# A change to a kernel

A Trainium2 kernel in raw Bass. Each change is traced through the code before it is run; then its result is given, and at the end why.

## The inputs

From the reference program:

~~~python
kernel_name = 'mk_conv_preact_d4_conv_nhwc128_r2_d8515e'
~~~

The reference program's inputs, by name, type and shape:

~~~text
x: float32 [1, 256, 256, 64]
L0_conv_Wa1: float32 [64, 16]
L0_conv_ba1: float32 [16]
L0_conv_Wa2: float32 [64, 16]
L0_conv_ba2: float32 [16]
L0_conv_Wb1: float32 [64, 16]
L0_conv_bb1: float32 [16]
L0_conv_Wb2: float32 [64, 16]
L0_conv_bb2: float32 [16]
L0_conv_ln2_g: float32 [16]
L0_conv_ln2_b: float32 [16]
L0_conv_Wg: float32 [64, 64]
L0_conv_bg: float32 [64]
L0_conv_Wz: float32 [16, 64]
L0_conv_bz: float32 [64]
L1_conv_mask: float32 [1, 256, 256]
L1_conv_pi_w: float32 [64, 64]
L1_conv_gi_w: float32 [64, 64]
L1_conv_pi_b: float32 [64]
L1_conv_gi_b: float32 [64]
L1_conv_po_w: float32 [64, 32]
L1_conv_go_w: float32 [64, 32]
L1_conv_po_b: float32 [64]
L1_conv_go_b: float32 [64]
L1_conv_ni_w: float32 [64]
L1_conv_ni_b: float32 [64]
L1_conv_no_w: float32 [32]
L1_conv_no_b: float32 [32]
L2_conv_norm_in_w: float32 [64]
L2_conv_norm_in_b: float32 [64]
L2_conv_g_in_w: float32 [128, 64]
L2_conv_p_in_w: float32 [128, 64]
L2_conv_g_out_w: float32 [64, 64]
L2_conv_norm_out_w: float32 [64]
L2_conv_norm_out_b: float32 [64]
L2_conv_p_out_w: float32 [64, 64]
L3_conv_src_mask: float32 [1, 256]
L3_conv_norm_scale: float32 [64]
L3_conv_norm_bias: float32 [64]
L3_conv_W_left: float32 [64, 64]
L3_conv_b_left: float32 [64]
L3_conv_W_right: float32 [64, 64]
L3_conv_b_right: float32 [64]
L3_conv_W_lgate: float32 [64, 64]
L3_conv_b_lgate: float32 [64]
L3_conv_W_rgate: float32 [64, 64]
L3_conv_b_rgate: float32 [64]
L3_conv_W_ogate: float32 [64, 64]
L3_conv_b_ogate: float32 [64]
L3_conv_out_norm_scale: float32 [64]
L3_conv_out_norm_bias: float32 [64]
L3_conv_W_out: float32 [64, 64]
L3_conv_b_out: float32 [64]
~~~

## The kernel

This version passes the check below. Parts that the changes do not touch are left out, as marked.

~~~python
from contextlib import ExitStack
import numpy as np
import concourse.bass as bass
from concourse import mybir
F32 = mybir.dt.float32
BF16 = mybir.dt.bfloat16
ALU = mybir.AluOpType
ACT = mybir.ActivationFunctionType
ds = bass.ds
P = 128
N = 256
C = 64
HALF = N * N // 2
T = 512
# ... lines 15 to 18 left out
SB = 5
# ... lines 20 to 25 left out
SEL_IN, SEL_ROW, SEL_4 = 0, 4 * SB, 4 * SB + 32
NSEL = SEL_4 + 4 * P
K_ALL = K_SEL + NSEL
def constants():
    k = np.zeros((P, K_ALL), np.float32)
    row = np.arange(P)
    k[:, K_ID:K_ID + P] = np.eye(P)
    for at, n in ((K_C64, 64), (K_C32, 32), (K_C16, 16)):
        k[:, at:at + P] = np.eye(P) - (row[:, None] // n == row[None] // n) / n
    k[:, K_GRP:K_GRP + P] = (row[:, None] % C // 2 == row[None] % C // 2) / 4
    for part in range(3):
        k[row, K_SUM + 6 * (SB - 1) + 2 * part + row // C] = 1 / C
    for part in range(2):
        k[:, K_LATER + part] = row % 32 % 6 // 2 > part
    for t in range(NT):
        if SQUARED_ON_VECTOR(t // 2):
            first = 64 * (t % 2) + 32 * (t % 4 // 2) + 6 * (t // 4 % SB)
            k[first:first + 6, K_UNSHIFT + t // 4 // SB] = 1
# ... lines 44 to 50 left out
    for part in range(3):
        k[32 * part + row[0:32], K_SEL + SEL_ROW + row[0:32]] = 1
        for unit in range(4):
            for q in range(4):
                for h in range(2):
                    col = K_SEL + SEL_4 + unit * P + 32 * q + 16 * h
# ... lines 57 to 63 left out
class Steps:
    def __init__(self, sem):
        self.sem, self.n = sem, 0
# ... lines 67 to 76 left out
SLOT = {name: n for n, name in enumerate(WEIGHTS)}
# ... lines 78 to 82 left out
VEC = {name: n for n, name in enumerate(VECTORS)}
# ... lines 84 to 90 left out
BIAS = {name: n for n, (name, _, _) in enumerate(FOLDED)}
STACKED = ["g2", "p2", "g3", "p3"]
class Core:
    def __init__(self, nc, ctx, ins, out):
        self.nc, self.ins, self.out = nc, ins, out
        self.spent = []
        def sb(name, shape, dt=F32):
            return ctx.enter_context(nc.sbuf_tensor(name, shape, dt))
        self.xT = sb("xT", [P, HALF])
        self.w = sb("w", [P, len(WEIGHTS), P])
        self.ident = sb("ident", [P, P])
        self.c64 = sb("c64", [P, P])
        self.grp = sb("grp", [P, P])
        self.summer = sb("summer", [P, WIN])
        self.cols = sb("cols", [P, 9])
        self.sel = sb("sel", [P, NSEL], BF16)
# ... lines 107 to 113 stand in the diff
        self.first_tile, self.tile_stats = flat[:, 2 * NT + 6:2 * NT + 12], flat[:, 2 * NT + 12:]
        self.shift = self.fold[:, 12:13]
        self.counted_on_vector = {0: list(range(3, NT, 3)), 1: list(range(3, NT, 4)), 2: []}
        self.work = sb("work", [P, 15872])
        self.banks = ctx.enter_context(nc.psum_tensor("banks", [P, 8, T], F32))
        self.bank = [self.banks[:, n, :] for n in range(8)]
        self.hid_d = {0: nc.dram_tensor("hidden0", (2, VP, 2, 32, T), F32).ap(),
                      1: nc.dram_tensor("hidden1", (2, VP, 2, C, T), F32).ap(),
                      2: nc.dram_tensor("hidden_rows", (2, VP, 2, P, T), F32).ap()}
        self.hid_d[3] = self.hid_d[2]
        self.products = {nq: nc.dram_tensor(f"products{nq}", (2, VP, 2, C // nq, T), F32).ap() for nq in (1, 2, 4)}
        self.gate_d = nc.dram_tensor("gate_rows", (P, PITCH), F32).ap()
    def two_banks(self, first):
# ... lines 127 to 143 stand in the diff
        words = n if dt == F32 else (n + 1) // 2
        ap = self.work[:, at:at + words]
        if dt != F32:
            ap = ap.bitcast(dt)
        if len(shape) == 2:
            ap = ap.rearrange("p (a b) -> p a b", a=shape[0])
        if len(shape) == 3:
            ap = ap.rearrange("p (a b c) -> p a b c", a=shape[0], b=shape[1])
        assert at + words <= self.work.shape[1], (shape, at)
        return ap, at + words
    def sems(self, phase, names):
        if not self.spent or self.spent[-1][0] != phase:
            if len(self.spent) >= 2:
                for s in self.spent[-2][1]:
                    self.nc.gpsimd.sem_clear(s)
            if len(self.spent) >= 3:
                for s in self.spent[-3][1]:
                    self.nc.release_semaphore(s)
            self.spent.append((phase, []))
        found = [self.nc.alloc_semaphore(f"{phase}_{n}") for n in names.split()]
        self.spent[-1][1].extend(found)
        return found
def weight_layout(ins):
    w = np.zeros((P, len(RAW), P), np.float32)
    def put(name, r, c, block):
        w[r:r + block.shape[0], SLOT[name], c:c + block.shape[1]] = block
    for h in range(2):
        for s in range(2):
            for k, ab in enumerate("ab"):
                put("w12", h * C, s * 64 + h * 32 + k * 16, ins[f"L0_conv_W{ab}{s + 1}"])
        put("wg", h * C, h * C, ins["L0_conv_Wg"])
        for q in range(4):
            put(f"wz{q}", q * 32 + h * 16, h * C, ins["L0_conv_Wz"])
        for name in ("gi", "pi"):
            put(name, h * C, h * C, ins[f"L1_conv_{name}_w"].T)
        for name in ("po", "go"):
            for q in range(2):
                put(f"{name}{q}", q * 64 + h * 32, h * C, ins[f"L1_conv_{name}_w"].T)
        for name, raw, at in (("g2", "g_in_w", 0), ("p2", "p_in_w", 0), ("go2", "g_out_w", h * C),
                              ("pout", "p_out_w", h * C)):
            put(name, h * C, at, ins[f"L2_conv_{raw}"].T)
        for name, raw, at in (("g3", "lgate", 0), ("g3", "rgate", C), ("p3", "left", 0), ("p3", "right", C),
                              ("go3", "ogate", h * C), ("wout", "out", h * C)):
            put(name, h * C, at, ins[f"L3_conv_W_{raw}"])
    return w
def vector_layout(ins):
    v = np.zeros((P, len(VECTORS)), np.float32)
    for s in range(2):
        for h in range(2):
            for k, ab in enumerate("ab"):
                v[s * 64 + h * 32 + k * 16:s * 64 + h * 32 + k * 16 + 16, VEC["b12"]] = ins[f"L0_conv_b{ab}{s + 1}"]
    layer = {**dict.fromkeys(VECTORS[1:5], "L0"), **dict.fromkeys(VECTORS[5:13], "L1"),
             **dict.fromkeys(VECTORS[13:17], "L2"), **dict.fromkeys(VECTORS[17:], "L3")}
    for name, l in layer.items():
        sides = {"b_gates": ("b_lgate", "b_rgate"), "b_values": ("b_left", "b_right")}.get(name, (name,))
        raw = np.concatenate([ins[f"{l}_conv_{side}"] for side in sides])
        v[:, VEC[name]] = np.tile(raw, P // raw.shape[0])
    return v
def begin(core):
    nc, ins, bank = core.nc, core.ins, core.bank
    KC, BUFS, BANKS, PAIRED = 16, 3, 6, 6
    LOADS, PER = N // KC, KC // 4
    AT_ZC, AT_BIAS, AT_SCALE, AT_CUTS, AT_CUTS_KEPT = 16, 20, 24, 32, 34
    x = ins["x"].rearrange("a (v h r) (n k) c -> h (a n) v r (k c)", h=2, r=4, k=KC)
    xin, at = core.area([BUFS, 2 * KC * C], 0)
    xpix, at = core.area([PAIRED, T], at)
    consts, at = core.area([K_ALL], at)
    zc_t, at = core.area([P], at)
# ... lines 212 to 214 left out
    def columns(names, first=0, last=None):
        at = SLOT[names[0]]
        return core.w[:, at + first:at + (last or len(names)), :].rearrange("p n m -> p (n m)")
    cuts = [(n, a, min(a + 4, len(f[0]))) for n, f in enumerate(FOLDS) for a in range(0, len(f[0]), 4)]
    cut_bank = lambda n: bank[BANKS + n % 2][:, 0:(cuts[n][2] - cuts[n][1]) * P]
    with ExitStack() as ctx:
        (ident_in, weights_in, paired, turned, counted, kept, zc_made, bias_mm, zc_mm, scaled, bias_sb, placed, placed_p, centred,
         cut_kept) = core.sems("begin", "ident_in weights_in paired turned counted kept zc_made bias_mm zc_mm scaled bias_sb "
                               "placed placed_p centred cut_kept")
        landed = core.sems("begin", "in0 in1 in2")
        block = ctx.enter_context(nc.Block())
        @block.sync
        def _(sp):
            sp.dma_start(consts[:, K_ID:K_ID + P], ins["constants"][:, K_ID:K_ID + P]).then_inc(ident_in, 16)
            for i in range(LOADS):
                at_least(sp, paired, PER * (i - BUFS + 1))
                for h in range(2):
                    sp.dma_start(xin[:, i % BUFS, h * KC * C:(h + 1) * KC * C], x[h, i]).then_inc(landed[i % BUFS], 16)
        @block.tensor
        def _(pe):
            def turn(t):
                pe.wait_ge(paired, t + 1)
                at_least(pe, kept, t - BANKS + 1)
                for k in range(4):
                    mm = pe.transpose(bank[t % BANKS][:, k * P:(k + 1) * P], xpix[:, t % PAIRED, k * P:k * P + P],
                                      consts[:, K_ID:K_ID + P])
                mm.then_inc(turned, 1)
            def biases():
                pe.wait_ge(weights_in, 48)
                for n, (name, _, shift) in enumerate(FOLDED):
                    rows = slice(0, C if name in STACKED else P)
                    mm = pe.matmul(bank[BANKS][:, n:n + 1], w(name)[rows, :], col(shift)[rows, :], start=True, stop=True)
                mm.then_inc(bias_mm, 1)
                pe.wait_ge(zc_made, 1)
                pe.transpose(bank[BANKS + 1][:, 0:P], zc_t, consts[:, K_ID:K_ID + P]).then_inc(zc_mm, 1)
            def cut(n):
                f, first, last = cuts[n]
# ... lines 252 to 258 left out
                pe.matmul(cut_bank(n), consts[:, centre:centre + P], columns(names, first, last), start=True,
# ... lines 260 to 268 left out
        def _(dve):
            def scale():
# ... lines 271 to 273 left out
                for n, (name, b, _) in enumerate(FOLDED):
                    if b:
                        made = dve.tensor_tensor(core.bias[:, n:n + 1], bank[BANKS][:, n:n + 1], col(b), ALU.add)
                    else:
                        made = dve.tensor_copy(core.bias[:, n:n + 1], bank[BANKS][:, n:n + 1])
                    made.then_inc(bias_sb, 1)
# ... lines 280 to 291 left out
        def _(act):
# ... lines 293 to 295 left out
            def keep_cut(n):
                f, first, last = cuts[n]
                act.wait_ge(centred, n + 1)
                nc.scalar.copy(columns(FOLDS[f][0], first, last), cut_bank(n)).then_inc(cut_kept, 1)
# ... lines 300 to 306 left out
        def _(pool):
# ... lines 308 to 323 left out
def fold_group_norm(core):
    nc, bank = core.nc, core.bank
    f = core.fold
    mean_var, gmean, dev, spread, gvar, r, b = (f[:, 0:2], f[:, 2:3], f[:, 3:4], f[:, 4:5], f[:, 5:6], f[:, 6:7], f[:, 7:8])
    b12, bg = f[:, 8:9], f[:, 9:10]
    w = lambda name: core.w[:, SLOT[name], :]
    with ExitStack() as ctx:
        dve_s, pe_s, pow_s = core.sems("fold0", "dve pe pow")
        block = ctx.enter_context(nc.Block())
        @block.vector
        def _(dve):
# ... lines 335 to 353 left out
        def _(pool):
            pool.wait_ge(dve_s, 5)
            pool.tensor_tensor(r, gvar, core.cols[:, 2:3], ALU.pow).then_inc(pow_s, 1)
        @block.tensor
        def _(pe):
# ... lines 359 to 361 left out
            pe.matmul(bank[1][:, 0:1], core.grp[:, :], spread, start=True, stop=True).then_inc(pe_s, 1)
# ... lines 363 to 366 left out
def project0(core, b12):
    nc, bank, xT = core.nc, core.bank, core.xT
    PAIRS, RING, OUT = NT // 2, 4, 3
    first, at = core.area([RING, T], 0)
    prod, at = core.area([RING, T], at)
    hid, at = core.area([OUT, 2, T], at)
# ... lines 373 to 376 left out
    with ExitStack() as ctx:
        biased, mm, one, two, act_s = core.sems("proj0", "biased mm one two act")
        stored = core.sems("proj0", "st0 st1 st2")
        block = ctx.enter_context(nc.Block())
        @block.tensor
        def _(pe):
            for p in range(PAIRS):
                at_least(pe, two, p - RING + 1)
                for s in range(2):
                    for k, side in enumerate(sides):
                        t = tile(p, k)
                        made = pe.matmul(bank[2 * (p % RING) + s][side, :], wst[:, sides[s]], xT[:, t * T:t * T + T],
                                         start=True, stop=True)
                    made.then_inc(mm, 1)
        @block.scalar
        def _(act):
            def factor(p):
                if p == 0:
                    act.wait_ge(biased, 4)
                act.wait_ge(mm, 2 * p + 1)
                at_least(act, two, p - RING + 1)
                nc.scalar.activation(first[:, p % RING, :], bank[2 * (p % RING)][:, :], ACT.Identity,
                                     bias=b_of[0]).then_inc(one, 1)
            def sigmoid(p):
# ... lines 401 to 403 left out
                nc.scalar.activation(hid[:, p // 2 % OUT, p % 2, :], prod[:, p % RING, :], ACT.Sigmoid).then_inc(act_s, 1)
# ... lines 405 to 410 left out
        def _(dve):
# ... lines 412 to 415 left out
            for p in range(PAIRS):
                dve.wait_ge(mm, 2 * p + 2)
                dve.wait_ge(one, p + 1)
                at_least(dve, act_s, p - RING + 1)
                dve.scalar_tensor_tensor(out=prod[:, p % RING, :], in0=bank[2 * (p % RING) + 1][:, :], scalar=b_of[1],
                                         in1=first[:, p % RING, :], op0=ALU.add, op1=ALU.mult).then_inc(two, 1)
        @block.sync
        def _(sp):
# ... lines 424 to 428 left out
class GroupNorm:
    def __init__(self, core, layer, phase, names, sums_w):
        f = core.fold
        self.core, self.layer, self.names, self.sums_w = core, layer, names, sums_w
        self.mean_var, self.gmean, self.dev, self.spread, self.gvar, self.r = (f[:, 0:2], f[:, 2:3], f[:, 3:4], f[:, 4:5],
                                                                               f[:, 5:6], f[:, 6:7])
        self.shifts, self.twice_mean = f[:, 7:9], f[:, 9:10]
        self.mean_shifts, self.unshift = f[:, 16:18], f[:, 18:22]
        (self.steps, self.mean_in, self.gmean_in, self.spread_in, self.var_in, self.rooted, self.mm, self.weighed,
         self.shifts_in, self.scaled, self.shifted) = core.sems(
            phase, "steps mean_in gmean_in spread_in var_in rooted mm weighed shifts_in scaled shifted")
    def on_vector(self, dve):
        core, step = self.core, Steps(self.steps)
        mean, var = self.mean_var[:, 0:1], self.mean_var[:, 1:2]
        on_vector = core.counted_on_vector[self.layer - 1]
        def then(ins):
            step.done(ins)
            step.wait(dve)
        then(dve.tensor_reduce(core.total, core.tile_sums, axis=mybir.AxisListType.X, op=ALU.add))
# ... lines 448 to 459 left out
        then(dve.scalar_tensor_tensor(out=self.spread, in0=self.dev, scalar=-1.0, in1=self.dev, op0=ALU.mult, op1=ALU.mult))
        then(dve.scalar_tensor_tensor(out=var, in0=core.total[:, 1:2], scalar=1.0 / HALF, in1=self.spread,
                                      op0=ALU.mult, op1=ALU.add))
        dve.wait_ge(self.mm, 1)
# ... lines 464 to 468 left out
        dve.wait_ge(self.mm, 2)
        dve.tensor_scalar(self.gvar, core.bank[1][:, 0:1], 0.0, core.cols[:, 0:1], ALU.max, ALU.add).then_inc(self.var_in, 1)
        dve.wait_ge(self.rooted, 1)
# ... lines 472 to 483 left out
        dve.wait_ge(self.mm, 3)
        dve.tensor_tensor(self.mean_shifts, self.shifts, core.bank[6][:, 0:2], ALU.subtract).then_inc(self.shifted, 1)
        dve.wait_ge(self.shifted, 1)
        dve.tensor_scalar(self.unshift, core.cols[:, 5:9], self.mean_shifts[:, 1:2], None, ALU.mult).then_inc(self.shifted, 1)
    def on_pool(self, pool):
        pool.wait_ge(self.var_in, 1)
        pool.tensor_tensor(self.r, self.gvar, self.core.cols[:, 2:3], ALU.pow).then_inc(self.rooted, 1)
    def on_tensor(self, pe):
        core = self.core
        pe.wait_ge(self.mean_in, 1)
        pe.matmul(core.bank[0][:, 0:1], core.grp[:, :], self.mean_var[:, 0:1], start=True, stop=True).then_inc(self.mm, 1)
        pe.wait_ge(self.spread_in, 1)
        pe.matmul(core.bank[1][:, 0:1], core.grp[:, :], self.spread, start=True, stop=True).then_inc(self.mm, 1)
        pe.wait_ge(self.shifts_in, 1)
        pe.matmul(core.bank[6][:, 0:2], core.c64[:, :], self.shifts, start=True, stop=True).then_inc(self.mm, 1)
def project(core, layer, gate_w, value_w, ogate_w):
    nc, bank, xT = core.nc, core.bank, core.xT
    stacked = ogate_w is not None
    NG = 3 if stacked else 1
    PAIRS = NT // 2
    H, RP, SLOTS = 4, 3, 8
    STAT, MEAN = [bank[2], bank[3], bank[6], bank[7]], [bank[4], bank[5], bank[0], bank[1]]
    SETS_OF_ROOTS = len(STAT)
    FAC = bank[2:4]
    AT_VB = 6 if stacked else 0
    GB = [bank[4], bank[5], bank[0], bank[1]] if stacked else bank[4:6]
    VB = bank[6:8] if stacked else [bank[0], bank[1], bank[6], bank[7]]
    sq, _ = core.area([SLOTS, 2 * T], 0)
    h, at = core.area([H, T], 0)
    res, at = core.area([RP, NG, 2 * T], at)
    mean_sq, at = core.area([2, T], max(at, 2 * SLOTS * T))
    sd, at = core.area([2, T], at)
    rec, at = core.area([T], at)
    high, at = core.area([2, T], at, BF16)
    parts, at = core.area([SETS_OF_ROOTS, T], at, BF16)
    sums_w, at = core.area([2, WIN], at)
# ... lines 520 to 531 left out
        at = 64 * (q % 2) + 32 * (q // 2)
# ... lines 533 to 537 left out
    with ExitStack() as ctx:
        norm = GroupNorm(core, layer, f"proj{layer}", [n for n in (gate_w, value_w, ogate_w) if n], sums_w)
        (sq_a, sq_v, sum_mm, mean_sb, var_sb, sd_sb, rec_sb, split, fac_mm, h_sb, gate_mm, val_mm, gate_sb,
         val_sb) = core.sems(f"proj{layer}", "sq_a sq_v sum_mm mean_sb var_sb sd_sb rec_sb split fac_mm h_sb gate_mm "
                             "val_mm gate_sb val_sb")
        stored = core.sems(f"proj{layer}", "st0 st1 st2")
        block = ctx.enter_context(nc.Block())
        @block.tensor
        def _(pe):
            def two_tiles(outs, weights, movings, made):
                for out, x, first, second in ((outs[0], movings[0], lower, upper), (outs[1], movings[1], upper, lower)):
                    pe.matmul(out[first, :], weights[lower, lower], x[lower, :], start=True, stop=True)
                    pe.matmul(out[second, :], weights[upper, upper], x[upper, :], start=True,
                              stop=True).then_inc(made, 1)
            def one_half(out, name, t, half, made):
                rows = halves[half]
                for side in halves:
                    mm = pe.matmul(out[side, :], w(name)[rows, side], h[rows, t % H, :], start=True, stop=True)
                mm.then_inc(made, 1)
            def sums(s, banks, kind, moving):
                for q in range(4):
                    window = 6 * (SB - 1 - s % SB)
                    mm = pe.matmul(banks[s // SB][quadrant(q), :], sums_w[:, kind, window:window + 32], moving(q),
                                   start=(s % SB == 0), stop=(s == last_step(s // SB)))
                return mm
            def statistics(s):
# ... lines 564 to 570 left out
                sums(s, STAT, 1, lambda q: sq[:, (2 * s + q // 2) % SLOTS, q % 2 * T:q % 2 * T + T]).then_inc(sum_mm, 1)
            def factors(t):
                if t >= NT:
                    return
                x = t // 4 // SB
                if t % (4 * SB) == 0:
                    pe.wait_ge(split, 4 * x + 4)
                if t == 0:
                    pe.wait_ge(var_sb, 4)
                at_least(pe, h_sb, t)
                for n in range(2):
                    first = SEL_IN + 2 * (SB * (t % 4 // 2) + t // 4 % SB)
                    for h, side in enumerate(halves):
                        one = core.sel[halves[n], first + h:first + h + 1].broadcast_to([C, C])
                        mm = pe.matmul(FAC[n][side, :], one, parts[halves[n], x, :], start=True, stop=True)
                    mm.then_inc(fac_mm, 1)
# ... lines 587 to 636 left out
        def _(act):
# ... lines 638 to 653 left out
            def sigmoid(n, name, t, column):
                act.wait_ge(gate_mm, n + 1)
                nc.scalar.activation(result(t, column), GB[n % 4][:, :], ACT.Sigmoid, bias=bias(name)).then_inc(gate_sb, 1)
            def two_sigmoids(n, name, u, column, count):
                act.wait_ge(gate_mm, n + 2)
                first = (4, 0)[n % 4 // 2] if stacked else 4
# ... lines 660 to 693 left out
        def _(pool):
            norm.on_pool(pool)
            for x in range(SETS_OF_ROOTS):
                rest = sd[:, x % 2, :]
                pool.wait_ge(rec_sb, x + 1)
                pool.tensor_scalar(high[:, 0, :], rec, later[0], None, ALU.mult).then_inc(split, 1)
                pool.wait_ge(split, 4 * x + 1)
                pool.tensor_tensor(rest, rec, high[:, 0, :], ALU.subtract).then_inc(split, 1)
                pool.wait_ge(split, 4 * x + 2)
                pool.tensor_scalar(high[:, 1, :], rest, later[1], None, ALU.mult).then_inc(split, 1)
                pool.wait_ge(split, 4 * x + 3)
                pool.tensor_tensor(parts[:, x, :], rest, high[:, 1, :], ALU.subtract).then_inc(split, 1)
        @block.vector
        def _(dve):
# ... lines 708 to 714 left out
            def variance(x):
                dve.wait_ge(mean_sb, x + 1)
                at_least(dve, split, 4 * (x - 1))
                var = sd[:, x % 2, :]
# ... lines 719 to 721 left out
                dve.tensor_scalar(var, var, 0.0, None, ALU.max).then_inc(var_sb, 1)
# ... lines 723 to 726 left out
            def two_normed(u):
                if u >= PAIRS:
                    return
                dve.wait_ge(fac_mm, 2 * u + 2)
# ... lines 731 to 738 left out
            def normed(t):
                if t >= NT:
                    return
                dve.wait_ge(fac_mm, t + 1)
# ... lines 743 to 747 left out
                dve.scalar_tensor_tensor(out=h[:, t % H, :], in0=xT[:, t * T:t * T + T], scalar=norm.gmean,
                                         in1=FAC[t % 2][:, :], op0=ALU.subtract, op1=ALU.mult).then_inc(h_sb, 1)
# ... lines 750 to 762 left out
            dve.wait_ge(norm.steps, 1)
# ... lines 764 to 796 left out
        def _(sp):
# ... lines 798 to 802 left out
            def store(u):
# ... lines 804 to 813 left out
                else:
                    sp.dma_start(core.gate_d[:, at:at + 2 * T], res[:, s, 0, :]).then_inc(stored[s], 16)
                sp.wait_ge(val_sb, 4 * u + 4)
                for half in range(2):
                    sp.dma_start(core.hid_d[layer][:, u, half].rearrange("w c x -> c w x"),
                                 res[:, s, half + 1, :].rearrange("c (w x) -> c w x", w=2)).then_inc(stored[s], 16)
# ... lines 820 to 822 left out
def mix(core, layer, channels, offsets, turned, turns, cz, rows_out, mask, mask_t, sums):
# ... lines 824 to 826 left out
    SINGLES, RING = 4, 4
    OUT = {0: 3, 1: 2, 2: 3, 3: 4}[layer]
    X = 2 * N
# ... lines 830 to 832 left out
    zs, at = core.area([2 * OUT, X], (2 if mask is None else 4) * X)
    ab, at = core.area([4 * RING, X], at)
    sq, at = core.area([2, X], at)
    if turned:
        tt, at = core.area([4, X], at)
    if row_mask:
        columns_mask, at = core.area([N], at)
# ... lines 840 to 842 left out
    TB = [[bank[0], bank[1]], [bank[2], bank[3]]]
    ZB = [bank[4], bank[5]]
    MB = bank[6]
# ... lines 846 to 848 left out
    def source(o, c, n):
        first = offsets[c >= turned][o] + (c - turned if c >= turned else c)
        return image[:, :, :, first:first + n, :].rearrange("w v h m x -> (v h) w (m x)")
    with ExitStack() as ctx:
        (mask_in, mask_mm, mask_sb, masked_a, masked_b, turn_mm, ta_sb, tb_sb, z_mm, z_sb, sq_sb, s1_sb, s2_sb, begun,
         shifted) = core.sems(f"mix{layer}", "mask_in mask_mm mask_sb masked_a masked_b turn_mm ta_sb tb_sb z_mm z_sb "
                              "sq_sb s1_sb s2_sb begun shifted")
        single = core.sems(f"mix{layer}", " ".join(f"single{c}" for c in range(SINGLES)))
        landed = core.sems(f"mix{layer}", " ".join(f"in{n}" for n in range(RING)))
        stored = core.sems(f"mix{layer}", " ".join(f"st{n}" for n in range(OUT)))
        t_sb = (ta_sb, tb_sb)
        block = ctx.enter_context(nc.Block())
        def places(o, c, n):
            first = o * 2 * RING + c % (2 * RING)
# ... lines 863 to 881 left out
        def _(sp):
# ... lines 883 to 902 left out
        def _(pe):
            def ready(c, o):
# ... lines 905 to 914 left out
            def turn(c):
                for o in range(2):
                    if turns_of(c)[o]:
                        ready(c, o)
                        at_least(pe, t_sb[o], c - 1)
                        x = loaded(o, c).rearrange("p (h k) -> p h k", h=2)
                        for kk in range(2):
                            for r in range(2):
                                mm = pe.transpose(TB[o][c % 2][:, kk * N + r * P:kk * N + r * P + P],
                                                  x[:, r, inner(kk, c)], core.ident[:, :])
                        mm.then_inc(turn_mm, 1)
            def product(c):
                for o in range(2):
                    if turns_of(c)[o]:
                        pe.wait_ge(t_sb[o], c + 1)
                    else:
                        ready(c, o)
                at_least(pe, sq_sb, c - 1)
                a, x = operand(0, c), operand(1, c)
                for r in range(2):
                    for kk in range(2):
                        mm = pe.matmul(ZB[c % 2][:, r * N:r * N + N], a[:, kk, rows_of(r, c)], x[:, kk, :],
                                       start=(kk == 0), stop=(kk == 1))
                mm.then_inc(z_mm, 1)
            if layer == 1:
                pe.wait_ge(mask_in, 16)
                for kk in range(2):
                    for r in range(2):
                        mm = pe.transpose(MB[:, kk * N + r * P:kk * N + r * P + P], mask[:, r, kk * P:kk * P + P],
                                          core.ident[:, :])
                mm.then_inc(mask_mm, 1)
# ... lines 946 to 951 left out
        def _(act):
            def turned_a(c):
                if turns_of(c)[0] and not masked_turn:
                    act.wait_ge(turn_mm, nturn * c + 1)
                    at_least(act, z_mm, c - 1)
                    nc.scalar.copy(turned_to(0, c), TB[0][c % 2][:, :]).then_inc(ta_sb, 1)
            def out(c):
# ... lines 959 to 962 left out
                nc.scalar.copy(zs[:, c % (2 * OUT), :], ZB[c % 2][:, :]).then_inc(z_sb, 1)
# ... lines 964 to 968 left out
            if layer == 1:
                act.dma_start(mask, core.ins["L1_conv_mask"].rearrange("a (p e) k -> p (a e) k", e=2)).then_inc(mask_in, 16)
            if layer == 3:
                m = core.ins["L3_conv_src_mask"]
                act.dma_start(mcol, m.rearrange("a (p e) -> p (a e)", e=2)).then_inc(mask_in, 16)
                act.dma_start(columns_mask, m.broadcast_to([P, N])).then_inc(mask_in, 16)
# ... lines 975 to 985 left out
        def _(dve):
            flat_mask = mask.rearrange("p h k -> p (h k)") if mask is not None else None
            def masked(c):
                if masked_load(c):
                    wait_loaded(dve, c)
                    for o, made in enumerate((masked_a, masked_b)):
                        dve.tensor_tensor(loaded(o, c), loaded(o, c), flat_mask, ALU.mult).then_inc(made, 1)
# ... lines 993 to 997 left out
            def turned_b(c):
                for o in range(2):
# ... lines 1000 to 1007 left out
                    if masked_turn:
                        made = dve.tensor_tensor(to, turned_bank, blocks(mask_t), ALU.mult)
                    else:
                        made = dve.tensor_copy(to, turned_bank)
                    made.then_inc(t_sb[o], 1)
            def summed(c):
                dve.wait_ge(z_sb, c + 1)
                if c == 0:
                    dve.tensor_reduce(shift, zs[:, 0, :], axis=mybir.AxisListType.X, op=ALU.add).then_inc(shifted, 1)
                    dve.wait_ge(shifted, 1)
                    dve.tensor_scalar(shift, shift, -1.0 / X, None, ALU.mult).then_inc(shifted, 1)
# ... lines 1019 to 1029 left out
            if layer == 3:
                dve.wait_ge(mask_in, 32)
                dve.tensor_tensor(msq, mcol, mcol, ALU.mult).then_inc(mask_sb, 1)
                for k in range(2):
                    dve.tensor_scalar(mask[:, k, :], columns_mask, mcol[:, k:k + 1], None, ALU.mult).then_inc(mask_sb, 1)
                dve.wait_ge(mask_sb, 1)
            dve.wait_ge(begun, 2)
            for c in range(2):
                masked(c)
            for c in range(channels):
                if c + 2 < channels:
                    masked(c + 2)
                turned_b(c)
                if c:
                    summed(c - 1)
            summed(channels - 1)
    return [(s, 16 * len(range(n, PAIRS, OUT))) for n, s in enumerate(stored)]
class Roots:
    def __init__(self, core, layer, cz, mask, sums, spread, at):
        X = 2 * N
        self.core, self.layer, self.cz, self.spread = core, layer, cz, spread
        self.s1, self.s2 = sums
        self.mask = mask.rearrange("p h k -> p (h k)")
        self.root, at = core.area([X], at)
# ... lines 1054 to 1061 stand in the diff
        core.nc.scalar.activation(self.root, self.s1, ACT.Square, scale=1.0 / self.cz,
                                  bias=core.fold[:, 11:12]).then_inc(self.squared, 1)
# ... lines 1064 to 1074 stand in the diff
        def then(ins):
            step.done(ins)
            step.wait(dve)
        dve.memset(self.spread[96:128, :, :], 0.0).then_inc(self.first, 1)
        dve.wait_ge(self.squared, 1)
# ... lines 1080 to 1088 stand in the diff
            then(dve.tensor_tensor(rec, rec, self.mask, ALU.mult))
        dve.tensor_copy(three[:, 0, :], rec).then_inc(self.split, 1)
        dve.wait_ge(self.split, 1)
        then(dve.tensor_tensor(var, rec, three[:, 0, :], ALU.subtract))
# ... lines 1093 to 1107 stand in the diff
    UNITS, IN, RING, LAG = NT // nq, 3, 4, 4
    per_quadrant = UNITS // 4
    out_w = {0: [f"wz{q}" for q in range(4)], 1: ["po0", "po1"], 2: ["pout"]}[layer]
    stored_gate = layer == 2
    counts_on_vector = core.counted_on_vector[layer]
    FAC, GB, OB = bank[0:2], bank[2:4], bank[4:8]
    term, at = core.area([RING, T], 0)
    z, at = core.area([IN, 2, T], 4 * T)
    gate, at = core.area([IN, 2, T] if stored_gate else [RING, T], at)
    spread, at = core.area([4, T], at, BF16)
    squares, at = core.area([2, T], at)
# ... lines 1119 to 1122 left out
    tile = lambda t: 2 * nq * (t // nq // 2) + t // nq % 2 + 2 * (t % nq)
    columns = lambda t: xT[:, tile(t) * T:tile(t) * T + T]
    own_rows = lambda q: slice(q * 2 * cz, (q + 1) * 2 * cz)
    with ExitStack() as ctx:
        roots = Roots(core, layer, cz, mask, sums, spread, at)
        fac_mm, zn_sb, gate_mm, gate_sb, out_mm, term_sb, x_sb, shifted, sq_sb, counted = core.sems(
            f"last{layer}", "fac_mm zn_sb gate_mm gate_sb out_mm term_sb x_sb shifted sq_sb counted")
        landed = core.sems(f"last{layer}", "in0 in1 in2")
        gates_in = core.sems(f"last{layer}", "gate0 gate1 gate2")
        block = ctx.enter_context(nc.Block())
        @block.sync
        def _(sp):
# ... lines 1135 to 1142 left out
            for i in range(UNITS // 2):
                b = i % IN
                at_least(sp, out_mm, 2 * nq * (i - IN + 1))
                sp.dma_start(z[:, b, :, :], core.products_of(nq, i)).then_inc(landed[b], 16)
                if stored_gate and i >= IN:
                    sp.wait_ge(term_sb, 2 * (i - IN + 1))
                    load_gates(i)
        @block.tensor
        def _(pe):
            def factor(s):
# ... lines 1153 to 1159 stand in the diff
            def gate_product(t, weights, moving):
                at_least(pe, gate_sb, t - 1)
                pe.matmul(GB[t % 2][:, :], weights, moving, start=True, stop=True).then_inc(gate_mm, 1)
            def out_product(t, moving):
                at_least(pe, term_sb, t - 3)
                r = own_rows(t % nq)
                pe.matmul(OB[t % 4][:, :], w(out_w[t % nq])[r, :], moving[r, :], start=True, stop=True).then_inc(out_mm, 1)
            def unit(s):
                tiles = range(nq * s, nq * s + nq)
# ... lines 1169 to 1173 left out
                if layer == 1:
                    for t in tiles:
                        r = own_rows(t % nq)
                        gate_product(t, w(f"go{t % nq}")[r, :], moving[r, :])
                for t in tiles:
                    out_product(t, moving)
# ... lines 1180 to 1188 stand in the diff
            def gated(t):
                act.wait_ge(gate_mm, t + 1)
                at_least(act, term_sb, t - RING + 1)
                nc.scalar.activation(gate[:, t % RING, :], GB[t % 2][:, :], ACT.Sigmoid, bias=gate_b).then_inc(gate_sb, 1)
            def square_sum(t):
# ... lines 1194 to 1201 left out
                nc.scalar.activation(squares[:, n % 2, :], columns(t), ACT.Square, bias=core.shift,
                                     accum_out=core.tile_sums[:, 1, t:t + 1]).then_inc(sq_sb, 1)
            roots.on_scalar(act)
            for t in range(NT + LAG):
                if t < NT and not stored_gate:
# ... lines 1207 to 1212 stand in the diff
                pool.wait_ge(term_sb, t + 1)
                pool.tensor_tensor(columns(t), columns(t), term[:, t % RING, :], ALU.add).then_inc(x_sb, 1)
        @block.vector
        def _(dve):
            def first_shift():
# ... lines 1218 to 1228 left out
            def normed(s):
# ... lines 1230 to 1234 left out
                dve.wait_ge(fac_mm, s + 1)
                dve.tensor_tensor(zt, FAC[s % 2][:, :], zt, ALU.mult).then_inc(zn_sb, 1)
            def gate_of(t):
                if not stored_gate:
                    dve.wait_ge(gate_sb, t + 1)
                    return gate[:, t % RING, :]
                if t % 2 == 0:
                    dve.wait_ge(gates_in[t // 2 % IN], 16 * (t // 2 // IN) + 16)
                return gate[:, t // 2 % IN, t % 2, :]
# ... lines 1244 to 1249 stand in the diff
                    gt = gate_of(t)
                    dve.wait_ge(out_mm, t + 1)
                    at_least(dve, x_sb, t - RING + 1)
                    dve.scalar_tensor_tensor(out=term[:, t % RING, :], in0=OB[t % 4][:, :], scalar=out_b, in1=gt,
                                             op0=ALU.add, op1=ALU.mult,
# ... lines 1255 to 1261 left out
def finish_out(core, mask, sums, products_out):
    nc, bank, xT = core.nc, core.bank, core.xT
    KC = 8
    PAIRS = NT // 2
    TERMS, RES, IN = 6, 4, 3
    FAC, GB, OB, TR = bank[0:2], bank[2:4], bank[4:6], bank[6:8]
    term, at = core.area([TERMS, T], 0)
    z, at = core.area([IN, 2, T], at)
    gate, at = core.area([IN, 2, T], at)
    spread, at = core.area([4, T], at, BF16)
    res, _ = core.area([RES, 2 * KC * C], at)
    w = lambda name: core.w[:, SLOT[name], :]
    vec = lambda name: core.vec[:, VEC[name]:VEC[name] + 1]
    lower, upper = slice(0, C), slice(C, 2 * C)
    dst = core.out.rearrange("a (v h r) (n k) c -> h v (a r n) (k c)", h=2, r=4, k=KC)
    with ExitStack() as ctx:
        roots = Roots(core, 3, C, mask, sums, spread, at)
        fac_mm, zn_sb, cen_mm, term_sb, out_mm, y_sb, x_sb, turn_mm, kept = core.sems(
            "last3", "fac_mm zn_sb cen_mm term_sb out_mm y_sb x_sb turn_mm kept")
        landed = core.sems("last3", "in0 in1 in2")
        gates_in = core.sems("last3", "gate0 gate1 gate2")
        stored = core.sems("last3", "st0 st1 st2 st3")
        block = ctx.enter_context(nc.Block())
        @block.sync
        def _(sp):
# ... lines 1287 to 1302 left out
        def _(pe):
            def two_tiles(outs, weights, movings, made):
                for out, x, first, second in ((outs[0], movings[0], lower, upper), (outs[1], movings[1], upper, lower)):
                    pe.matmul(out[first, :], weights[lower, lower], x[lower, :], start=True, stop=True)
                    pe.matmul(out[second, :], weights[upper, upper], x[upper, :], start=True,
# ... lines 1308 to 1314 stand in the diff
                    core.spread_factors(pe, 1, FAC[n], spread[:, q, :], j + n).then_inc(fac_mm, 1)
            def centre(u):
                pe.wait_ge(zn_sb, 2 * u + 2)
                at_least(pe, term_sb, 2 * u)
# ... lines 1319 to 1323 left out
            def turn(u):
                pe.wait_ge(x_sb, 2 * u + 2)
                for half in range(2):
                    at_least(pe, kept, 2 * (u - 1) + half + 1)
                    for k in range(4):
                        first = u * 2 * T + 4 * half + k
# ... lines 1330 to 1336 stand in the diff
                if u < PAIRS:
                    centre(u)
                if 1 <= u <= PAIRS:
                    out(u - 1)
# ... lines 1341 to 1343 left out
        def _(act):
# ... lines 1345 to 1349 left out
            def keep(u):
                r = u % RES
                at_least(act, stored[r], 32 * (u // RES))
                to = res[:, r, :].rearrange("p (h k c) -> p h k c", h=2, k=KC)
                for half in range(2):
                    act.wait_ge(turn_mm, 2 * u + half + 1)
                    nc.scalar.copy(to[:, :, 4 * half:4 * half + 4, :],
                                   TR[half][:, :].rearrange("p (k h c) -> p h k c", k=4, h=2)).then_inc(kept, 1)
                act.wait_ge(kept, 2 * u + 2)
                for h in range(2):
                    act.dma_start(dst[h, u], res[:, r, h * KC * C:(h + 1) * KC * C]
                                  ).then_inc(stored[r], 16)
            roots.on_scalar(act)
            for u in range(1, PAIRS + 3):
                if u <= PAIRS:
# ... lines 1365 to 1374 stand in the diff
                pool.tensor_tensor(x, x, term[:, t % TERMS, :], ALU.add).then_inc(x_sb, 1)
        @block.vector
        def _(dve):
            def normed(u):
                dve.wait_ge(landed[u % IN], 16 * (u // IN) + 16)
                for n in range(2):
                    zt = z[:, u % IN, n, :]
                    dve.wait_ge(fac_mm, 2 * u + n + 1)
                    dve.tensor_tensor(zt, FAC[n][:, :], zt, ALU.mult).then_inc(zn_sb, 1)
            def gated(u):
                dve.wait_ge(gates_in[u % IN], 16 * (u // IN) + 16)
                for n in range(2):
                    t = 2 * u + n
                    dve.wait_ge(cen_mm, t + 1)
                    at_least(dve, x_sb, t - TERMS + 1)
                    dve.scalar_tensor_tensor(out=term[:, t % TERMS, :], in0=GB[n][:, :], scalar=vec("out_norm_bias"),
# ... lines 1391 to 1396 stand in the diff
                gated(u)
def build(nc, ins, out):
    with ExitStack() as ctx:
        core = Core(nc, ctx, ins, out)
        sums = [core.area([2 * N], n * 2 * N)[0] for n in range(2)]
        mask, at = core.area([2, N], 2 * 2 * N)
        mask_t, _ = core.area([2 * N], at)
# ... lines 1404 to 1406 left out
        out = mix(core, 0, 16, [(0, 16)], 16, (True, False), 16, rows, None, None, sums)
        finish(core, 0, 4, bg, mask, sums, out)
        rows = project(core, 1, "gi", "pi", None)
        out = mix(core, 1, 32, [(0, 16), (32, 48)], 16, (True, True), 32, rows, mask, mask_t, sums)
        finish(core, 1, 2, None, mask, sums, out)
        rows = project(core, 2, "g2", "p2", "go2")
        out = mix(core, 2, C, [(0, C)], C, (True, True), 64, rows, None, None, sums)
        finish(core, 2, 1, None, mask, sums, out)
        rows = project(core, 3, "g3", "p3", "go3")
        out = mix(core, 3, C, [None, (0, C)], 0, (False, False), 64, rows, mask, None, sums)
        finish_out(core, mask, sums, out)
def kernel(**inputs):
# ... lines 1419 to 1424 left out
    for name, a in {**used, "weights": weight_layout(inputs), "vectors": vector_layout(inputs),
# ... lines 1426 to 1428 left out
        ins[name] = nc.dram_tensor(f"in_{name}", a.shape, mybir.dt.from_np(a.dtype), kind="ExternalInput").ap()
    out = nc.dram_tensor("out", (1, N, N, C), F32, kind="ExternalOutput").ap()
# ... lines 1431 to 1433 left out
~~~

## The check

Each version is built for the chip and then run in the instruction-level simulator with its race detector on. The run must end, and the outputs must be finite and agree with the reference within bounds. A version can fail by a data race, a semaphore race, a deadlock, NaN or inf, wrong values, a read of memory that it has not written, or a refusal by the build. The simulator fills memory that was never written with NaN and refuses most reads of bytes that still belong to an earlier tile.

## Change 1, to the kernel above

~~~diff
--- before.py
+++ after.py
@@ -107,7 +107,7 @@
         self.vec = sb("vec", [P, len(VECTORS)])
         self.bias = sb("bias", [P, len(FOLDED)])
         self.stats = sb("stats", [P, NT, 6])
-        self.fold = sb("fold", [P, 22])
+        self.fold = sb("fold", [P, 24])
         flat = self.stats[:, :, :].rearrange("p n s -> p (n s)")
         self.tile_sums = flat[:, 0:2 * NT].rearrange("p (a n) -> p a n", a=2)
         self.total, self.subset = flat[:, 2 * NT:2 * NT + 2], flat[:, 2 * NT + 2:2 * NT + 4]
@@ -127,17 +127,18 @@
         return self.banks[:, first:first + 2, :].rearrange("p n x -> p (n x)")
     def products_of(self, nq, n):
         return self.products[nq][:, nq * n:nq * n + nq].rearrange("w v h c x -> (v h c) w x")
-    def spread_factors(self, pe, nq, out, parts, k):
+    def spread_factors(self, pe, nq, out, parts, k, start=True, stop=True):
+        r = slice(0, parts.shape[0])
         if nq == 4:
-            sel = self.sel[:, SEL_4 + k * P:SEL_4 + k * P + P]
-            return pe.matmul(out[:, :], sel, parts, start=True, stop=True)
+            sel = self.sel[r, SEL_4 + k * P:SEL_4 + k * P + P]
+            return pe.matmul(out[:, :], sel, parts, start=start, stop=stop)
         n = C // nq
         for q in range(nq):
             for h in range(2):
                 row = 4 * (nq * (k // 2) + q) + 2 * h + k % 2
-                one = self.sel[:, SEL_ROW + row:SEL_ROW + row + 1].broadcast_to([P, n])
+                one = self.sel[r, SEL_ROW + row:SEL_ROW + row + 1].broadcast_to([parts.shape[0], n])
                 first = 64 * q + n * h
-                mm = pe.matmul(out[first:first + n, :], one, parts, start=True, stop=True)
+                mm = pe.matmul(out[first:first + n, :], one, parts, start=start, stop=stop)
         return mm
     def area(self, shape, at, dt=F32):
         n = int(np.prod(shape))
@@ -1054,8 +1055,10 @@
         self.var, at = core.area([X], at)
         self.rec, at = core.area([X], at)
         self.three, at = core.area([3, X], at, BF16)
-        self.squared, self.ready, self.rooted, self.split, self.first, self.others, self.steps = core.sems(
-            f"last{layer}", "squared ready rooted split first others steps")
+        if layer == 3:
+            self.mask_sq, at = core.area([X], at)
+        self.squared, self.ready, self.rooted, self.split, self.first, self.others, self.steps, self.masked = core.sems(
+            f"last{layer}", "squared ready rooted split first others steps masked")
     def on_scalar(self, act):
         core = self.core
         eps = core.cols[:, 1:2] if self.layer == 3 else core.cols[:, 0:1]
@@ -1064,11 +1067,15 @@
         core.nc.scalar.activation(core.fold[:, 14:15], core.cols[:, 0:1], ACT.Sqrt)
         act.wait_ge(self.ready, 1)
         core.nc.scalar.activation(self.root, self.var, ACT.Sqrt, bias=eps).then_inc(self.rooted, 1)
+        if self.layer < 2:
+            core.nc.scalar.activation(core.fold[:, 22 + self.layer:23 + self.layer], core.cols[:, 0:1], ACT.Sigmoid)
+    def copies(self, act, q):
+        act.wait_ge(self.split, 3)
         for n in range(3):
-            act.wait_ge(self.split, n + 1)
-            for q in range(1, 4):
-                core.nc.scalar.copy(self.spread[32 * n:32 * n + 32, q, :],
-                                    self.three[32 * q:32 * q + 32, n, :]).then_inc(self.others, 1)
+            self.core.nc.scalar.copy(self.spread[32 * n:32 * n + 32, q, :],
+                                     self.three[32 * q:32 * q + 32, n, :]).then_inc(self.others, 1)
+    def on_pool(self, pool):
+        pool.tensor_tensor(self.mask_sq, self.mask, self.mask, ALU.mult).then_inc(self.masked, 1)
     def on_vector(self, dve):
         step = Steps(self.steps)
         var, rec, three = self.var, self.rec, self.three
@@ -1080,9 +1087,11 @@
         then(dve.scalar_tensor_tensor(out=var, in0=self.s2, scalar=1.0 / self.cz, in1=self.root, op0=ALU.mult,
                                       op1=ALU.subtract))
         if self.layer == 3:
-            then(dve.tensor_tensor(var, var, self.mask, ALU.mult))
-            then(dve.tensor_tensor(var, var, self.mask, ALU.mult))
-        dve.tensor_scalar(var, var, 0.0, None, ALU.max).then_inc(self.ready, 1)
+            dve.wait_ge(self.masked, 1)
+            dve.scalar_tensor_tensor(out=var, in0=var, scalar=0.0, in1=self.mask_sq, op0=ALU.max,
+                                     op1=ALU.mult).then_inc(self.ready, 1)
+        else:
+            dve.tensor_scalar(var, var, 0.0, None, ALU.max).then_inc(self.ready, 1)
         dve.wait_ge(self.rooted, 1)
         then(dve.reciprocal(rec, self.root))
         if self.layer == 3:
@@ -1093,15 +1102,23 @@
         dve.tensor_copy(three[:, 1, :], var).then_inc(self.split, 1)
         dve.wait_ge(self.split, 2)
         dve.tensor_tensor(three[:, 2, :], var, three[:, 1, :], ALU.subtract).then_inc(self.split, 1)
+    def first_copies(self, dve):
+        dve.wait_ge(self.split, 3)
         for n in range(3):
-            if n == 2:
-                dve.wait_ge(self.split, 3)
-            dve.tensor_copy(self.spread[32 * n:32 * n + 32, 0, :], three[0:32, n, :]).then_inc(self.first, 1)
+            dve.tensor_copy(self.spread[32 * n:32 * n + 32, 0, :],
+                            self.three[0:32, n, :]).then_inc(self.first, 1)
+    def first_factors(self, pe, nq, outs):
+        for n in range(3):
+            pe.wait_ge(self.split, n + 1)
+            for k, out in enumerate(outs):
+                made = self.core.spread_factors(pe, nq, out, self.three[0:32, n, :], k, start=n == 0, stop=n == 2)
+                if n == 2:
+                    yield made
     def wait_spread(self, pe, q):
         if q == 0:
             pe.wait_ge(self.first, 4)
         else:
-            pe.wait_ge(self.others, 6 + q)
+            pe.wait_ge(self.others, 3 * q)
 def finish(core, layer, nq, bg, mask, sums, products_out):
     nc, bank, xT = core.nc, core.bank, core.xT
     cz = C // nq
@@ -1153,7 +1170,7 @@
                 if s >= UNITS:
                     return
                 x, k = s // per_quadrant, s % per_quadrant
-                if k == 0:
+                if s == 2 or x and k == 0:
                     roots.wait_spread(pe, x)
                 at_least(pe, zn_sb, s - 1)
                 core.spread_factors(pe, nq, FAC[s % 2], spread[:, x, :], k).then_inc(fac_mm, 1)
@@ -1180,9 +1197,11 @@
                 if layer == 0:
                     for t in tiles[2:4]:
                         gate_product(t, w("wg"), columns(t))
-            factor(0)
+            for made in roots.first_factors(pe, nq, FAC):
+                made.then_inc(fac_mm, 1)
             for s in range(UNITS):
-                factor(s + 1)
+                if s:
+                    factor(s + 1)
                 unit(s)
         @block.scalar
         def _(act):
@@ -1207,6 +1226,8 @@
                     gated(t)
                 if t >= LAG:
                     square_sum(t - LAG)
+                if t in (4, 7, 10):
+                    roots.copies(act, t // 3)
         @block.gpsimd
         def _(pool):
             for t in range(NT):
@@ -1244,6 +1265,7 @@
             roots.on_vector(dve)
             dve.memset(core.tile_sums[:, 1, :], 0.0).then_inc(counted, 1)
             normed(0)
+            roots.first_copies(dve)
             for s in range(UNITS):
                 normed(s + 1)
                 for t in range(nq * s, nq * s + nq):
@@ -1308,7 +1330,7 @@
                               stop=True).then_inc(made, 1)
             def factors(u):
                 q, j = 2 * u // JP, 2 * u % JP
-                if j == 0:
+                if u == 1 or q and j == 0:
                     roots.wait_spread(pe, q)
                 at_least(pe, zn_sb, 2 * u)
                 for n in range(2):
@@ -1330,7 +1352,8 @@
                         mm = pe.transpose(TR[half][:, k * P:(k + 1) * P], xT[:, first:(u + 1) * 2 * T:KC],
                                           core.ident[:, :])
                     mm.then_inc(turn_mm, 1)
-            factors(0)
+            for made in roots.first_factors(pe, 1, FAC):
+                made.then_inc(fac_mm, 1)
             for u in range(PAIRS + 3):
                 if u + 1 < PAIRS:
                     factors(u + 1)
@@ -1365,10 +1388,13 @@
                     biased(u - 1)
                 if u >= 3:
                     keep(u - 3)
+                if u in (2, 3, 4):
+                    roots.copies(act, u - 1)
             for r in range(RES):
                 act.wait_ge(stored[r], 32 * (PAIRS // RES))
         @block.gpsimd
         def _(pool):
+            roots.on_pool(pool)
             for t in range(NT):
                 x = xT[:, t * T:t * T + T]
                 pool.wait_ge(y_sb, t + 1)
@@ -1391,6 +1417,7 @@
                                              in1=gate[:, u % IN, n, :], op0=ALU.add, op1=ALU.mult).then_inc(term_sb, 1)
             roots.on_vector(dve)
             normed(0)
+            roots.first_copies(dve)
             for u in range(PAIRS):
                 if u + 1 < PAIRS:
                     normed(u + 1)
~~~

### Trace

1. Hunks in order.
- `fold` grows from 22 to 24 columns.
- `spread_factors` gains `start`/`stop` and limits rows to `parts.shape[0]`.
- `Roots.__init__` adds `mask_sq` (512 words, layer 3) and the semaphore `masked`.
- `on_scalar` adds a Sigmoid into fold column 22 or 23. The nine copies move to `copies(act, q)`, and `on_pool` squares the mask.
- `on_vector` merges the mask products.
- `first_copies`, `first_factors` and new `wait_spread` thresholds appear.
- `finish`: PE, ACT and DVE call sites change, with copies at t = 4, 7, 10.
- `finish_out`: the same on PE and DVE, plus copies at u = 2, 3, 4 and a pool call.

2. Fold width: columns 22 and 23 need width 24, which is given. The slice `22 + self.layer:23 + self.layer` gives 22 or 23 for layers 0 and 1. The growth is 8 bytes.

3. Does the split accumulation give the right factors? With 32 rows, `sel[0:32]` holds the part 0 selection for SEL_ROW: `k[32 * part + row[0:32], K_SEL + SEL_ROW + row[0:32]] = 1`. Each part n is read from `three[0:32, n, :]`, so three passes sum the three parts. The SEL_4 assignment is partly left out, so its part 0 rows are not proved here. Operands are bf16 on both sides, with K = 32 starting at partition 0.

4. Do interleaved groups clear each other's bits? The order is n=0 into FAC[0], FAC[1], then n=1, n=2. The two outputs are different banks. Within a bank, nq=1 writes partitions 0:64 and 64:128, and nq=2 writes 0, 32, 64, 96 in pieces of 32. The Trainium skill's PSUM page says `first_mm` clears bits by bank and written 32-partition quadrant, so these groups are apart. They accumulate correctly.

5. Semaphore counts. `fac_mm` gets 1 for k=0 and 1 for k=1, as `normed(0)` and `normed(1)` require. `first` gets 1 from the memset and 3 from `first_copies`, matching `wait_ge(self.first, 4)`. `others` gets 3 per q, so 3, 6, 9 match `3 * q`. PE waits `split` 1, 2, 3 for the matching parts, and both copy routines wait for 3.

6. Can `finish` deadlock? NT = 32768 / 512 = 64. For layer 0, UNITS = 16 and per_quadrant = 4. PE needs q=1 at `factor(4)`, issued before unit 3. ACT copies q=1 at t=4, after `gated(4)`, which needs unit 1 only. q=2 (t=7) still needs unit 1, while its reader is `factor(8)`; q=3 at t=10 needs unit 2, while its reader is `factor(12)`. Layers 1 and 2 have longer quadrants (8 and 16). DVE reaches `first_copies` after `normed(0)`, fed by `three` directly, so PE's wait at s=2 is met. No cycle appears.

7. Mask square. Mask occupies words 1024 to 1536 of `work`; `term` in `finish_out` starts at 0 and overlaps it. Does a term write overtake the pool read? DVE waits `masked` 1 in `on_vector` before any `gated`. Masking after `max` with a squared, non-negative factor equals the old order. The operands are SBUF on Pool, which is legal. This closes.

8. Where do Roots' buffers lie in `finish_out`, now that `three` is read later? Term 0..3072, z to 6144, gate to 9216, spread (2048 bf16, 1024 words) to 10240. Then `res, _ = core.area([RES, 2 * KC * C], at)` does not advance `at`: res covers 10240..14336 in slots of 2 * 8 * 64 = 1024 words. `Roots(core, 3, C, mask, sums, spread, at)` also begins at 10240:
- root 10240..10752, var ..11264, rec ..11776;
- three (1536 bf16, 768 words) 11776..12544: part 0 at 11776..12032, part 1 at 12032..12288, part 2 at 12288..12544;
- mask_sq 12544..13056.
Res slot 1 is 11264..12288, so it covers rec and parts 0 and 1 of `three` entirely.

9. Are all reads of `three` finished before slot 1 is written? ACT at u=2 issues copies q=1 and no keep. At u=3 it runs `keep(0)`, which writes slot 0 (10240..11264: root and var, both spent), then copies q=2, still sound. At u=4 the order is:
`if u >= 3: keep(u - 3)` then `if u in (2, 3, 4): roots.copies(act, u - 1)`.
`keep(1)` has r = 1 % 4 = 1 and writes all 1024 words of slot 1 on all 128 partitions. It then waits `kept` 4. After that, `copies(act, 3)` reads `self.three[96:128, n, :]`. Parts 0 and 1 are now output pixels. Before the change, all nine copies stood in `roots.on_scalar(act)`, ahead of the loop, so the overlap was harmless.

10. Is this a race instead? `keep(1)` waits `turn_mm`, which follows `x_sb` 4 and, through the pool's `y_sb` wait, DVE's `term_sb`; DVE ran `first_copies` before any `gated`. PE's direct reads precede its own turns. The overwrite and the q=3 read are both on ACT with the `kept` wait between. Earlier ACT copies precede `keep(1)` on a strict FIFO engine, as the Trainium skill's TensorE page states for ACT. Everything is ordered, only in the wrong order.

11. What do the corrupted values look like? fp32 results are reinterpreted as bf16. The low half of each fp32 word is mantissa noise taken as sign, exponent and mantissa. About one in 256 has an all-ones exponent, which is inf or NaN. Two parts with 256 low halves on 32 partitions give 16384 such values, about 64 non-finite ones. Many others are enormous.

12. Who consumes them? Spread q=3 feeds the last quarter of the factors (JP is left out; 64 tiles over four quadrants gives 16, so from u=24). The matmul multiplies every selected and unselected row, and zero times inf or NaN is NaN, so one bad row spoils a column for every output of that quarter. Those factors scale z, then reach term, x and `out`.

13. Remaining: PE needs q=1 at about u=8, while ACT issues it at u=2, so no hang is met first. `mask_sq` lies in slot 2, first written by `keep(2)` at u=5, long after its DVE read. The end at 13056 is below 15872.

14. Forecast: the certain fault is the q=3 copy reading `three` after `keep(1)` has overwritten parts 0 and 1. It occurs on every schedule and is ordered, so no race report is expected. Misread bf16 halves should give NaN or inf in the last quarter of the result; merely finite wrong values are the less likely form.

Verdict before the run: it produces NaN or inf (chance of passing: 3 in 100).

### Result

The version failed with a data race.

~~~text
RaceCondition: Single-core race (core 0)
WRITE(work) without proper synchronization with prior op READ(work) which is Activation instruction #1377, but this WRITE is only synchronized with Activation instructions through #1374.
Prior Instruction I-19163 : ACT TensorCopy wait:S[last3_split]>=3 out=[dt.bfloat16@work_set+19456:[[31744, 32], [1, 512]]] in=[dt.bfloat16@work_set+2055168:[[31744, 32], [1, 512]]]  update:S[last3_others]++1
Current Instruction I-19171 : ACT TensorCopy wait:S[last3_turn_mm]>=3 out=[dt.float32@work_set+11264:[[15872, 128], [512, 2], [1, 256]]] in=[dt.float32@banks_set+3072:[[4096, 128], [64, 2], [128, 4], [1, 64]]]  update:S[last3_kept]++1
~~~

## Trying a fix

Step 8 found the overlap, but step 10 wrongly took queue order as enough. READ I-19163 starts in partition 64 at bf16 23552, word 11776: `copies(act, 2)` reading part 0 of `three`. WRITE I-19171 at word 11264, waiting `turn_mm` 3, is the first half of `keep(1)` into slot 1, 11264 to 12288. The change moved this copy to u=3, just before `keep(1)` at u=4, and that wait proves nothing about #1377; known completion stops at #1374. `copies(act, 3)` comes later still and would read overwritten parts. A wait cures only the first hazard. `three` must lie outside `res`. The whole of `Roots` needs 2816 words from 14336, too many; `three` and `mask_sq` need 1280 and end at 15616. This keeps the staggered copies.

~~~diff
--- before.py
+++ after.py
@@ -1055,5 +1055,5 @@
         self.var, at = core.area([X], at)
         self.rec, at = core.area([X], at)
-        self.three, at = core.area([3, X], at, BF16)
+        self.three, at = core.area([3, X], at + 5 * X if layer == 3 else at, BF16)
         if layer == 3:
             self.mask_sq, at = core.area([X], at)
~~~

For layer 3 `rec` ends at 11776, and 5 * 512 more gives 14336, the end of `res`. So `three` moves to 14336..15104 and `mask_sq` to 15104..15616, below 15872, and no `keep` can touch a pending copy. `root`, `var` and `rec` still share slots 0 and 1, but PE waits `split` 3 before any turn, after their last reads. The other layers keep their layout. The remaining risk is a later fault in the last phase that this stop hid. Chance of passing: 88 in 100.

The patched version passed the check.

The run confirms that moving `three` and `mask_sq` past `res` clears the reported race and that no other fault shows in the check; the patched version was not run on a chip. It cures the fault and keeps the staggered copies, at the cost of 1280 words outside `res`. "`three` must lie outside `res`" is too strong: all copies proved complete before `keep(1)` would also serve. The literal `5 * X` holds only for this size of `res`.

## Why change 1 failed

The deciding rule comes from the message: a write by an ACT copy must be synchronized with a prior ACT copy's read of the same bytes, even on one engine. Before change 1 all nine copies stood in `roots.on_scalar(act)`, and the `kept` 2 wait in `keep(0)` came after them and before `keep(1)`.

The Trainium skill's TensorE page calls ACT strict FIFO, so harm from this read-then-write pair alone is unclear. The same overlay would harm a chip: `copies(act, 3)` comes after `keep(1)` in program order and reads overwritten parts. That outcome was not run.

The trace in hindsight. Step 10 is the wrong one: "Earlier ACT copies precede `keep(1)` on a strict FIFO engine". Issue order was taken as the ordering the checker accepts, and the q=2 copies were cleared on it. Apart from the body of `biased`, which is left out and is called between them and `keep(1)`, the printed code around them showed the gap, and the message confirms it: the last ACT self-wait before them is `act.wait_ge(kept, 2 * u + 2)` in `keep(0)`, they increment only `others`, and the next `keep` waits on `turn_mm` and, once its slot is reused, `stored`. The Trainium skill's VectorE page also warns that program order does not make every same-engine dependence safe, though its measured cases are reads after writes.

Steps 8 and 9 recount correctly, and their q=3 overwrite is a real second fault. It stands later than the reported pair; the patched version lacks it, because `three` is outside `res`. The NaN estimate of steps 11 and 12 was not run; step 14 wrongly expected no race report.

To carry over. When reads of scratch move into a loop that reuses its bytes, list for each moved read the first overlapping write and the semaphore wait or explicit drain that proves that read complete, even when both are on ACT. Strict FIFO issue does not satisfy this race check. Check also that each moved read still comes before that write in program order: a read that now comes after it gets the new bytes, and no wait at the write repairs that.
